# Residual block: group norm, two quantised convolutions with batch norm, skip

A Trainium2 kernel in raw Bass, and a series of changes to it. Each change is traced through the code, then its result is given.

The 32 images of 64 channels are handled as 16 pairs, two images on the 128 partitions. In each of two phases ScalarE and VectorE build high and low parts of the normalised input, TensorE convolves them with nine taps into PSUM in four rounds a pair, and VectorE gathers batch statistics. In the last part the pairs of `TWO_PASS` are finished in SBUF by ScalarE and VectorE. The pairs of `RING` go through PSUM: ScalarE seeds a bank, TensorE adds a term through a diagonal matrix, and VectorE applies the maximum and adds `x`; the two pairs of `AGAIN` are convolved again first. SP issues the loads and stores, Pool makes coefficients and diagonal matrices, and counted semaphores order all engines.

## The inputs

The reference program's inputs, by name, type and shape:

~~~text
x: float32 [32, 64, 56, 56]
L0_conv_w1: float32 [64, 64, 3, 3]
L0_conv_b1: float32 [64]
L0_conv_gamma1: float32 [64]
L0_conv_beta1: float32 [64]
L0_conv_w2: float32 [64, 64, 3, 3]
L0_conv_b2: float32 [64]
L0_conv_gamma2: float32 [64]
L0_conv_beta2: float32 [64]
~~~

## The kernel

This version passes the check below. Parts that the changes do not touch are left out, as marked.

~~~python
from contextlib import ExitStack
import concourse.bass as bass
from concourse import mybir
F32 = mybir.dt.float32
F16 = mybir.dt.float16
BF16 = mybir.dt.bfloat16
U32 = mybir.dt.uint32
ALU = mybir.AluOpType
ACT = mybir.ActivationFunctionType
AX = mybir.AxisListType
P = 128
GN_EPS = 1e-5
BN_EPS = 1e-5
QMAX = 127.0
ROUND = 12582912.0
GN_SCALE = 512.0
GN_GAIN = GN_SCALE * 2.0 ** 0.5
BN_SCALE = 64.0
def conv_block_kernel(nc, x, w1, b1, g1, be1, w2, b2, g2, be2, out):
    NIMG, C, H, W = x.shape
    assert C == 64 and H == 56 and W == 56 and NIMG == 32
    NP = NIMG // 2
    PIX = H * W
    J = H // 2
    KB = J + 1
    AREA = 2 * KB * W
    RB = 7
    CH = RB * W
    NQ = J // RB
    NT = C * 9
    RES = 13
    SPILL = NP - RES
    LEAD = 2
    NJ = 2
    NPC = 5
    BUF = (0, 1, 2, 1)
    GN_CHUNK = 8 * W
    NGN = PIX // GN_CHUNK
    PAIR2 = [*range(SPILL, NP), *range(SPILL)]
    SLOT2 = [t + SPILL if t < RES - SPILL else t - (RES - SPILL) for t in range(NP)]
    IN_PSUM = 1
    AGAIN = (7, 10)
    RELOADED = NP - 1
    ORDER3 = (SPILL, NP - 1, *range(SPILL + 1, SPILL + 6), 0, SPILL + 6, SPILL + 7, 1, *range(SPILL + 8, NP - 1), 2)
    assert sorted(ORDER3) == list(range(NP))
    PAIR3 = [PAIR2[t] for t in ORDER3]
    SLOT3 = [None if u == IN_PSUM or u in AGAIN else SLOT2[ORDER3[5 if u == RELOADED else u]] for u in range(NP)]
    FREE = SLOT2[NP - 1]
    TWO_PASS = (0, 5, 6, 8, 9)
    RING = [u for u in range(NP) if u not in TWO_PASS]
    CUTS0 = [0, CH, 2 * CH, 4 * CH, 6 * CH, PIX]
    PARTS0 = len(CUTS0) - 1
    STORES = [PARTS0, 2, 2, 2, 1, 2, 2, 2, 2, 2, 2, 1, 1, 1, 2, 4]
    STRIP = AREA - PIX
    EARLY = RES * STRIP
    IN_STRIPS = 5
    CUTS2 = {u: (0, EARLY if u == IN_STRIPS else PIX // 2, PIX) for u in TWO_PASS}
    ACT_MADE = [*((t, j) for t in range(3) for j in range(1, 4)), (4, None)]
    SUMMED = [(4, 0), (4, 2), (4, 3)] + [(t, q) for t in range(5, 13) for q in (1, 0, 2, 3)] + [(13, 0), (13, 2), (14, 0), (14, 2), (15, 0)]
    BN_PLAN = {4: [(0, 0)], 5: [(0, 1), (0, 2)], 6: [(0, 3), (1, 0)], 7: [(1, 1), (1, 2)], 8: [(1, 3), (2, 0)],
               9: [(2, 1), (2, 2)], 10: [(2, 3), (3, 0)], 11: [(3, 1), (3, 2)], 12: [(3, 3)],
               14: [(4, 1), (13, 1), (13, 3), (14, 1)], 15: [(14, 3), (15, 1), (15, 2), (15, 3)]}
    BN_ORDER = [[r for t in sorted(BN_PLAN) for r in BN_PLAN[t]], [(t, q) for t in range(NP) for q in range(NQ)]]
    BN_GROUPS = ((16, 23, 24), (16, 32, 48, 60, 63, 64))
    assert sorted([*SUMMED, *BN_ORDER[0]]) == BN_ORDER[1]
    SPILL_AT = (6, 8, 10)
    LOAD_BEHIND = {0: (5,), 1: (6,), 2: (7, 8), 3: (9, 10), 4: (11,), 5: (12,)}
    with ExitStack() as ctx:
        def sb(name, shape, dt):
            return ctx.enter_context(nc.sbuf_tensor(name, shape, dt))
        def psum(name, shape, dt):
            return ctx.enter_context(nc.psum_tensor(name, shape, dt))
        def sem(name):
            return ctx.enter_context(nc.semaphore(name))
        y1_spill = nc.dram_tensor("y1_spill", [SPILL, P, AREA], F32, kind="Internal").ap()
        y2_spill = nc.dram_tensor("y2_spill", [P, PIX], F32, kind="Internal").ap()
# ... lines 77 to 80 left out
        def part(n):
            nonlocal used
            used += n
            assert used <= AREA
            return xa[:, used - n:used]
# ... lines 86 to 106 left out
        def carve(n):
            nonlocal small_used
            small_used += n
            assert small_used <= P
            return small[:, small_used - n:small_used]
# ... lines 112 to 182 left out
        bn_sd_ready = [sem(f"bn_sd_ready{n}") for n in (1, 2)]
        bn_coef_ready = [sem(f"bn_coef_ready{n}") for n in (1, 2)]
        halo_done = sem("halo_done")
        y1_spilled = [sem(f"y1_spilled{n}") for n in range(SPILL)]
        y1_loaded = [sem(f"y1_loaded{n}") for n in range(SPILL)]
        y2_spilled = sem("y2_spilled")
        strips_loaded = sem("strips_loaded")
        y2_loaded = sem("y2_loaded")
        skip_coef = sem("skip_coef")
        again_coef = sem("again_coef")
        x3_loaded = [sem(f"x3_loaded{u}") for u in range(NP)]
        first_affine_ready = sem("first_affine_ready")
        two_affine_ready = sem("two_affine_ready")
        diag_clear = sem("diag_clear")
        skip_diag_ready = sem("skip_diag_ready")
        scale_diag_ready = sem("scale_diag_ready")
        part_diag_ready = sem("part_diag_ready")
        kept_warm = sem("kept_warm")
# ... lines 201 to 215 left out
        A1, B1, A2, B2 = bn_w[:, 0, 8:9], bn_w[:, 0, 9:10], bn_w[:, 1, 8:9], bn_w[:, 1, 9:10]
        def pair_view(t, i):
            return t[2 * i:2 * i + 2].rearrange("n c h w -> (n c) (h w)")
        def piece(ap, ph, j):
            flat = lambda a: a.rearrange("p s r w -> p s (r w)")
            if ph == 0:
# ... lines 222 to 226 left out
            return [flat(v[:, :, first:stop])]
        def whole(ap, ph):
            return ap[:, 0:PIX] if ph == 0 else ap
        def slot_of(ph, t):
            return slots[:, (t % RES) if ph == 0 else SLOT2[t]]
        def hi_of(t):
            return split[:, t % 2, 0]
        def lo_of(t):
            return split[:, t % 2, 1]
        def round_rows(slot, ph, q):
            if ph == 0:
                v = slot.rearrange("p (s m) -> p s m", s=2)[:, :, W:]
            else:
                v = slot[:, 0:PIX].rearrange("p (s m) -> p s m", s=2)
            return v[:, :, q * CH:(q + 1) * CH]
        def slot3(u):
            return slots[:, SLOT3[u]]
# ... lines 244 to 253 left out
        def bank_of(ph, t, q, a):
            if (ph, t, q) == (1, NP - 1, NQ - 1):
                return conv_ps[:, NQ - 1, a]
            return conv_ps[:, BUF[q], a]
        def rounds_of(ap, first, stop):
            return ap.rearrange("p (s m) -> p s m", s=2)[:, :, first * CH:stop * CH]
        def banked(ap, u, k):
            if u == IN_PSUM or u in AGAIN:
                return rounds_of(ap, k, k + 1)
            return ap[:, 2 * k * CH:2 * (k + 1) * CH].rearrange("p (s m) -> p s m", s=2)
        def sums_in(k):
            return conv_ps[:, k, :, 0:CH]
        def out_of(u):
            return x3[u] if u == IN_PSUM or u in AGAIN else slot3(u)[:, 0:PIX]
        def again_sums1(q):
            return conv_ps[:, 0, :, 0:CH + W] if q == 0 else sums_in(q)
        def again_rows2(ap, q):
            v = ap.rearrange("p (s r m) -> p s r m", s=2, m=W)
            first = 0 if q == 0 else RB * q + 1
            return v[:, :, first:RB * q + RB + 1].rearrange("p s r m -> p s (r m)")
        def half_of(u, k):
            return slice(CUTS2[u][k], CUTS2[u][k + 1])
        def strips(ap):
            return ap.rearrange("p (s m) -> p s m", s=RES)
        def nth(u, k):
            return NQ * RING.index(u) + k + 1
        def first_two(u):
            return PARTS0 + 2 * (TWO_PASS.index(u) - 1)
        bn_flat = bn_tup[:, :, :].rearrange("p n c -> p (n c)")
        skip_diag, scale_diag = small[:, :], bn_flat[:, 0:P]
# ... lines 284 to 286 left out
        def _(sp):
            for n in range(NGN):
                cols = slice(n * GN_CHUNK, (n + 1) * GN_CHUNK)
                sp.dma_start(slots[:, 0, cols], pair_view(x, 0)[:, cols]).then_inc(x0_loaded[n], 16)
            def load_in_quarters(t):
                n = PIX // 4
                for k in range(4):
                    sp.dma_start(slots[:, t, k * n:(k + 1) * n], pair_view(x, t)[:, k * n:(k + 1) * n]).then_inc(x_loaded[t], 16)
            for t in range(1, 4):
                load_in_quarters(t)
            sp.wait_ge(round_done[0], 1)
            load_in_quarters(4)
            for t in range(NP):
# ... lines 300 to 310 left out
                if t in SPILL_AT:
                    n = SPILL_AT.index(t)
                    sp.wait_ge(bn_seen[0], BN_ORDER[0].index((n, NQ - 1)) + 1)
                    sp.dma_start(y1_spill[n], slots[:, n]).then_inc(y1_spilled[n], 16)
                if t - 1 in SPILL_AT:
                    n = SPILL_AT.index(t - 1)
                    sp.wait_ge(y1_spilled[n], 16)
                    sp.dma_start(slots[:, n, 0:PIX], pair_view(x, RES + n)).then_inc(x_loaded[RES + n], 16)
            for t in range(SPILL):
                sp.wait_ge(evacuated[1], NQ * (t + 1))
            sp.dma_start(y2_spill, slots[:, SLOT2[SPILL - 1], 0:PIX]).then_inc(y2_spilled, 16)
            for t in range(SPILL):
                sp.wait_ge(evacuated[1], NQ * (t + SPILL + 1))
                sp.wait_ge(bn_seen[1], NQ * (t + 1))
                if t == SPILL - 1:
                    sp.wait_ge(y2_spilled, 16)
                sp.dma_start(slots[:, SLOT2[NP - SPILL + t]], y1_spill[t]).then_inc(y1_loaded[t], 16)
            def load(u):
                first = EARLY if u == IN_STRIPS else 0
                sp.dma_start(x3[u][:, first:], pair_view(x, PAIR3[u])[:, first:]).then_inc(x3_loaded[u], 16)
            def wait_stored(u):
                sp.wait_ge(stored[u], 16 * STORES[u])
            def wait_out(u):
                if u in TWO_PASS:
                    sp.wait_ge(two_out, first_two(u) + 2)
                else:
                    sp.wait_ge(ring_out, nth(u, NQ - 1))
            sp.wait_ge(evacuated[1], NQ * (2 * SPILL + 1))
            sp.wait_ge(lo_ready[1], NQ)
            load(3)
            sp.wait_ge(lo_ready[1], NQ * NP)
            load(0)
            sp.dma_start(slots[:, :, PIX:AREA], strips(pair_view(x, PAIR3[IN_STRIPS])[:, 0:EARLY])).then_inc(strips_loaded, 16)
            sp.wait_ge(round_done[1], NQ * (NP - 1))
            load(1)
            sp.wait_ge(round_done[1], NQ * NP)
            load(2)
            def store_first():
                for k in range(PARTS0):
                    cols = slice(CUTS0[k], CUTS0[k + 1])
                    sp.wait_ge(two_out, k + 1)
                    sp.dma_start(pair_view(out, PAIR3[0])[:, cols], out_of(0)[:, cols]).then_inc(stored[0], 16)
                    sp.dma_start(x3[4][:, cols], pair_view(x, PAIR3[4])[:, cols]).then_inc(x3_loaded[4], 16)
            def store_two_pass(u):
                for k in range(2):
                    cols = half_of(u, k)
                    sp.wait_ge(two_out, first_two(u) + k + 1)
                    sp.dma_start(pair_view(out, PAIR3[u])[:, cols], out_of(u)[:, cols]).then_inc(stored[u], 16)
            def store_ring(u):
                n = NQ // STORES[u]
                for first in range(0, NQ, n):
                    sp.wait_ge(ring_out, nth(u, first + n - 1))
                    if u == IN_PSUM or u in AGAIN:
                        view = lambda ap: rounds_of(ap, first, first + n)
                    else:
                        view = lambda ap: ap[:, 2 * first * CH:2 * (first + n) * CH]
                    sp.dma_start(view(pair_view(out, PAIR3[u])), view(out_of(u))).then_inc(stored[u], 16)
            store_first()
            store_ring(1)
# ... lines 370 to 387 left out
            sp.wait_ge(y2_spilled, 16)
            sp.dma_start(slot3(RELOADED)[:, 0:PIX], y2_spill).then_inc(y2_loaded, 16)
            store_ring(7)
            wait_out(7)
# ... lines 392 to 406 left out
        def _(pool):
            def evacuation_scale(n):
                pool.wait_ge(qscale_ready, n + 1)
                nc.gpsimd.tensor_scalar(evac_scale[:, n:n + 1], qscale[:, n:n + 1],
                                        1.0 / (GN_SCALE, BN_SCALE)[n], None, ALU.mult).then_inc(evac_scale_ready, 1)
                pool.wait_ge(evac_scale_ready, n + 1)
            nc.gpsimd.memset(identf, 0.0).then_inc(consts_set, 1)
            pool.wait_ge(consts_set, 1)
            nc.gpsimd.memset(ones, 1.0).then_inc(consts_set, 1)
            nc.gpsimd.memset(wmat[1][:, :, :], 0.0).then_inc(consts_set, 1)
# ... lines 417 to 419 left out
            nc.gpsimd.memset(pos_round, ROUND).then_inc(consts_set, 1)
            pool.wait_ge(consts_set, 7)
            evacuation_scale(0)
            pool.wait_ge(eye_made, 1)
            for a in range(4):
                rows = slice(32 * a, 32 * a + 32)
                for h in range(2):
                    cols = slice(C * h + 32 * (a % 2), C * h + 32 * (a % 2) + 32)
                    nc.gpsimd.tensor_scalar(bn_avg[rows, cols], eye[rows, :], 0.5 / (NP * NQ), None,
                                            ALU.mult).then_inc(averages_made, 1)
                    pool.wait_ge(averages_made, 2 * a + h + 1)
            STEPS = 7
            for t in range(NJ, NP):
                m = t % 2
                base = STEPS * (t - NJ)
                tmp = lambda c: gn_tmp[:, m, c:c + 1]
                pool.wait_ge(gn_swapped, t + 1)
                nc.gpsimd.tensor_tensor(tmp(0), gn_mv[:, m, 0:1], gn_swap[:, m, 0:1], ALU.subtract).then_inc(gn_pool, 1)
                nc.gpsimd.tensor_tensor(gn_sum[:, m, :], gn_mv[:, m, :], gn_swap[:, m, :], ALU.add).then_inc(gn_pool, 1)
                pool.wait_ge(gn_pool, base + 1)
                nc.gpsimd.tensor_scalar(tmp(1), tmp(0), tmp(0), 0.5, ALU.mult, ALU.mult).then_inc(gn_pool, 1)
                pool.wait_ge(gn_pool, base + 3)
                nc.gpsimd.tensor_scalar(tmp(2), gn_sum[:, m, 1:2], tmp(1), 2 * GN_EPS, ALU.add, ALU.add).then_inc(gn_pool, 1)
                pool.wait_ge(gn_pool, base + 4)
                nc.gpsimd.tensor_tensor(tmp(3), tmp(2), neg_half, ALU.pow).then_inc(gn_pool, 1)
                pool.wait_ge(gn_pool, base + 5)
                nc.gpsimd.tensor_scalar(tmp(4), tmp(3), tmp(3), tmp(2), ALU.mult, ALU.mult).then_inc(gn_pool, 1)
                pool.wait_ge(gn_pool, base + 6)
                nc.gpsimd.tensor_scalar(tmp(5), tmp(4), -0.5 * GN_GAIN, 1.5 * GN_GAIN, ALU.mult, ALU.add).then_inc(gn_pool, 1)
                pool.wait_ge(gn_pool, base + 7)
                nc.gpsimd.tensor_tensor(gn_s_all[:, t:t + 1], tmp(5), tmp(3), ALU.mult).then_inc(gn_scale_ready, 1)
                pool.wait_ge(gn_scale_ready, t - NJ + 1)
                nc.gpsimd.tensor_scalar(gn_b_all[:, t:t + 1], gn_s_all[:, t:t + 1], gn_sum[:, m, 0:1], -0.5, ALU.mult,
                                        ALU.mult).then_inc(gn_coef_ready, 1)
            evacuation_scale(1)
            pool.wait_ge(wmat_ready, 2)
            pool.wait_ge(round_done[0], NQ * NP)
            nc.gpsimd.memset(skip_diag, 0.0).then_inc(diag_clear, 1)
            pool.wait_ge(diag_clear, 1)
            pool.wait_ge(skip_coef, 1)
            for h in range(2):
                half = slice(C * h, C * h + C)
                nc.gpsimd.tensor_scalar(skip_diag[half, half], bn_avg[half, half], skip_s[half, PAIR3[IN_PSUM]:PAIR3[IN_PSUM] + 1],
                                        2.0 * NP * NQ, ALU.mult, ALU.mult).then_inc(skip_diag_ready, 1)
            pool.wait_ge(skip_diag_ready, 2)
            pool.wait_ge(bn_sums[1], len(BN_GROUPS[1]))
            nc.gpsimd.memset(bn_flat, 0.0).then_inc(diag_clear, 1)
            pool.wait_ge(diag_clear, 2)
            pool.wait_ge(skip_coef, 3)
            for h in range(2):
                half = slice(C * h, C * h + C)
                nc.gpsimd.tensor_scalar(scale_diag[half, half], bn_avg[half, half], A2[half], 2.0 * NP * NQ, ALU.mult,
                                        ALU.mult).then_inc(scale_diag_ready, 1)
            pool.wait_ge(scale_diag_ready, 2)
            for h in range(2):
                half = slice(C * h, C * h + C)
                nc.gpsimd.tensor_scalar(part_diag[half, half], bn_avg[half, half], 2.0 * NP * NQ / GN_SCALE, None,
                                        ALU.mult).then_inc(part_diag_ready, 1)
        @block.scalar
        def _(sc):
# ... lines 480 to 484 left out
            def affine(ph, t):
                if ph == 0:
                    return ACT.Identity, gn_b_all[:, t:t + 1], gn_s_all[:, t:t + 1]
                return ACT.Relu, B1, A1
            def wait_source(ph, t):
                if ph == 0:
                    sc.wait_ge(gn_coef_ready, t + 1)
                elif t >= NP - SPILL:
                    sc.wait_ge(y1_loaded[t - (NP - SPILL)], 16)
                else:
                    sc.wait_ge(halo_done, 32 * (PAIR2[t] + 1))
            def hi_whole(ph, t):
                func, bias, scale = affine(ph, t)
                wait_source(ph, t)
                nc.scalar.activation(whole(hi_of(t), ph), whole(slot_of(ph, t), ph), func, bias=bias,
                                     scale=scale).then_inc(hi_ready[ph], NQ)
            def hi_piece(ph, t, j):
                func, bias, scale = affine(ph, t)
                if j == 0:
                    wait_source(ph, t)
                for h, a in zip(piece(hi_of(t), ph, j), piece(slot_of(ph, t), ph, j)):
                    ins = nc.scalar.activation(h, a, func, bias=bias, scale=scale)
                ins.then_inc(hi_ready[ph], 1)
            def hi_and_act(t, j):
                hi_piece(0, t, j)
                func, bias, scale = affine(0, t)
                for a in piece(slot_of(0, t), 0, j):
                    ins = nc.scalar.activation(a, a, func, bias=bias, scale=scale)
                ins.then_inc(act_ready, 1)
            def act_whole(t):
                func, bias, scale = affine(0, t)
                a = whole(slot_of(0, t), 0)
                nc.scalar.activation(a, a, func, bias=bias, scale=scale).then_inc(act_ready, 1)
# ... lines 518 to 536 left out
            def sum_squares(t, q):
                if (t, q) in SUMMED:
                    n = SUMMED.index((t, q))
                    if n >= 2:
                        sc.wait_ge(squared, n - 1)
                    nc.scalar.activation(squares[n % 2], conv_ps[:, BUF[q], :, 0:CH], ACT.Square, bias=par[:, 0:1],
                                         scale=evac_scale[:, 0:1], accum_out=ysums[:, 1, n:n + 1]).then_inc(squared, 1)
            def weight_round(n):
                sc.wait_ge(inverse_ready, n + 1)
                nc.scalar.activation(wraw[n], wraw[n], ACT.Identity, bias=pos_round,
                                     scale=wstat[0:C, n + 2:n + 3]).then_inc(rounded, 1)
            def weight_quantise(n, first, stop):
                if first == 0:
                    sc.wait_ge(rounded, n + 1)
                nc.scalar.activation(wq[n][:, first:stop], wraw[n].rearrange("o (i t) -> o t i", t=9)[:, first:stop], ACT.Identity,
                                     bias=neg_round).then_inc(quantised, 1)
            def gn_sqrt(t):
                sc.wait_ge(gn_var_ready, t + 1)
                nc.scalar.activation(gn_sd[:, :], gn_tmp[:, t % 2, 2:3], ACT.Sqrt).then_inc(gn_sd_ready, 1)
# ... lines 556 to 618 left out
            def bn_sqrt(ph):
                sc.wait_ge(bn_var_ready[ph], 1)
                nc.scalar.activation(bn_sd[:, ph:ph + 1], bn_w[:, ph, 3:4], ACT.Sqrt, scale=-1.0).then_inc(bn_sd_ready[ph], 1)
# ... lines 622 to 639 left out
            bn_sqrt(1)
            def first_affine(k):
                y = out_of(0)[:, CUTS0[k]:CUTS0[k + 1]]
                nc.scalar.activation(y, y, ACT.Identity, bias=skip_b[:, PAIR3[0]:PAIR3[0] + 1],
                                     scale=A2).then_inc(first_affine_ready, 1)
            def two_affine(u, k):
                y = out_of(u)[:, half_of(u, k)]
                nc.scalar.activation(y, y, ACT.Identity, bias=skip_b[:, PAIR3[u]:PAIR3[u] + 1],
                                     scale=A2).then_inc(two_affine_ready, 1)
            def seed_last(k):
                nc.scalar.activation(sums_in(k), sums_in(k), ACT.Identity, bias=bn_w[:, 1, 11:12],
                                     scale=bn_w[:, 1, 10:11]).then_inc(seeded, 1)
            def seed(u, k):
                if k == 0:
                    sc.wait_ge(x3_loaded[u], 16 * (PARTS0 if u == 4 else 1))
                sc.wait_ge(ring_out, nth(u, k) - NQ)
                i = PAIR3[u]
                nc.scalar.activation(sums_in(k), banked(x3[u], u, k), ACT.Identity, bias=skip_b[:, i:i + 1],
                                     scale=skip_s[:, i:i + 1]).then_inc(seeded, 1)
            def again_affine(r):
                i = PAIR3[AGAIN[r]]
                return again_w[:, 3 + r:4 + r], gn_s_all[:, i:i + 1]
            def make_act1(r):
                bias, scale = again_affine(r)
                sc.wait_ge(again_coef, len(AGAIN))
                sc.wait_ge(x3_loaded[AGAIN[r]], 16)
                if r == 0:
                    sc.wait_ge(ring_out, nth(2, NQ - 1))
                else:
                    sc.wait_ge(stored[4], 16 * STORES[4])
                nc.scalar.activation(again_fp32[r], x3[AGAIN[r]], ACT.Identity, bias=bias, scale=scale).then_inc(again_act1, 1)
            def make_hi1(r):
                bias, scale = again_affine(r)
                u = (IN_PSUM, 3)[r]
                sc.wait_ge(stored[u], 16 * STORES[u])
                nc.scalar.activation(again1[r][:, 0], x3[AGAIN[r]], ACT.Identity, bias=bias, scale=scale).then_inc(again_hi1, 1)
            def make_act2(r, q):
                sc.wait_ge(again_coef, len(AGAIN) + 2)
                if q == 0:
                    sc.wait_ge(again_lo1, r + 1)
                if (r, q) == (1, 0):
                    sc.wait_ge(two_out, first_two(IN_STRIPS) + 1)
                sc.wait_ge(again_conv1, NQ * r + q + 1)
                src = again_sums1(q)
                nc.scalar.activation(again_rows2(again2[r][:, 0], q), src, ACT.Relu, bias=again_w[:, 1:2],
                                     scale=again_w[:, 0:1]).then_inc(again_hi2, 1)
                nc.scalar.activation(src, src, ACT.Identity, bias=again_w[:, 1:2], scale=again_w[:, 0:1]).then_inc(again_act2, 1)
            def seed_again(r, q):
                sc.wait_ge(again_coef, len(AGAIN) + 3)
                sc.wait_ge(again_conv2, NQ * r + q + 1)
                nc.scalar.activation(sums_in(q), sums_in(q), ACT.Identity, bias=again_w[:, 2:3],
                                     scale=bn_w[:, 1, 10:11]).then_inc(seeded, 1)
# ... lines 692 to 737 left out
        def _(dve):
            def chain(semaphore):
                n = 0
                def step(ins):
                    nonlocal n
                    n += 1
                    ins.then_inc(semaphore, 1)
                    dve.wait_ge(semaphore, n)
                return step
# ... lines 747 to 759 left out
            def weight_absmax(n):
                dve.wait_ge(weights_loaded[n], 16)
                setup_step(nc.vector.tensor_reduce(wabs[0:C, n:n + 1], wraw[n], AX.X, ALU.max, apply_absolute_value=True))
                dve.wait_ge(consts_set, 7)
                nc.vector.tensor_scalar(wabsb, ones[0:C, :], wabs[0:C, n:n + 1], None, ALU.mult).then_inc(absmax_ready, 1)
            def weight_scale(n):
                dve.wait_ge(absmax_spread, n + 1)
                setup_step(nc.vector.tensor_reduce(wstat[:, n:n + 1], spread_ps, AX.X, ALU.max))
                nc.vector.tensor_scalar(qscale[:, n:n + 1], wstat[:, n:n + 1], 1.0 / QMAX, None, ALU.mult).then_inc(qscale_ready, 1)
                dve.wait_ge(qscale_ready, n + 1)
                nc.vector.reciprocal(wstat[:, n + 2:n + 3], qscale[:, n:n + 1]).then_inc(inverse_ready, 1)
# ... lines 771 to 782 left out
            def conv1_matrix():
                dve.wait_ge(transposed, 1)
                nc.vector.tensor_copy(wmat[0][:, :, :].rearrange("p t o -> p (t o)"), wt_ps[:, 0:NT]).then_inc(wmat_ready, 1)
            def conv2_matrix():
                dve.wait_ge(transposed, 2)
                nc.vector.tensor_scalar(wmat[1][:, :, :].rearrange("p t o -> p (t o)"), wt_ps[:, 0:NT], pow2[:, 0:1], None,
                                        ALU.mult).then_inc(wmat_ready, 1)
            def gn_stats(t, first=0, stop=NGN):
                m = t % 2
                if first == 0:
                    if t >= 1:
                        dve.wait_ge(x_loaded[t], 64 if t < RES else 16)
                    if t >= 2:
                        dve.wait_ge(gn_aggregated, t - 1)
# ... lines 797 to 829 left out
            def apart(ph, t, j):
                return (t < 2 and j == 0) if ph == 0 else t == 0
            def area_of(ph, t, j):
                if apart(ph, t, j):
                    return slots[:, RES - 1] if ph == 0 else xa
                return slot_of(ph, t)
# ... lines 836 to 860 left out
            def act_and_lo(ph, t, j=None):
                act(ph, t, j)
                lo(ph, t, j)
            bn_steps = [chain(s) for s in bn_step]
            taken = [0, 0]
            def bn_stats(ph, *rounds):
                for t, q in rounds:
                    n = taken[ph]
                    assert BN_ORDER[ph][n] == (t, q)
                    g = sum(n >= stop for stop in BN_GROUPS[ph])
                    first = BN_GROUPS[ph][g - 1] if g else 0
                    if n == first and g:
                        dve.wait_ge(bn_sums[ph], g)
                    last = (ph, t, q) == (0, NP - 1, NQ - 1)
                    raw = last or (ph, t) == (1, NP - 1)
                    if raw:
                        dve.wait_ge(round_done[ph], NQ * t + q + 1)
                        dve.wait_ge(evac_scale_ready, ph + 1)
                        rows = [bank_of(ph, t, q, s)[:, 0:CH] for s in range(2)]
                    else:
                        dve.wait_ge(evacuated[ph], NQ * t + q + 1)
                        rows = [round_rows(slot_of(ph, t), ph, q)[:, s] for s in range(2)]
                    for s in range(2):
                        if last and s == 1:
                            ins.then_inc(half_seen, 1)
                            dve.wait_ge(half_taken, 1)
                        ins = nc.vector.bn_stats(bn_tup[:, 2 * (n - first) + s, :], rows[s])
                    ins.then_inc(bn_seen[ph], 1)
                    taken[ph] += 1
                    if n + 1 == BN_GROUPS[ph][g]:
                        bn_accumulate(ph, first, n + 1, raw)
            def bn_accumulate(ph, first, stop, raw):
                step = bn_steps[ph]
                mean, second = bn_mv[:, 0:1], bn_mv[:, 1:2]
# ... lines 895 to 908 left out
            def bn_add_summed():
                step = bn_steps[0]
                dve.wait_ge(evacuated[0], NQ * (NP - 1) + 1)
                dve.wait_ge(squared, len(SUMMED))
                step(nc.vector.tensor_reduce(ytotal, ysums, AX.X, ALU.add))
                step(nc.vector.scalar_tensor_tensor(out=bn_acc[0][:, :], in0=ytotal, scalar=0.5 / CH, in1=bn_acc[0][:, :],
                                                    op0=ALU.mult, op1=ALU.add))
            def bn_coefficients(ph):
                step = chain(bn_chain[ph])
                v = lambda c: bn_w[:, ph, c:c + 1]
                mean, neg_mean, neg_var, root = v(0), v(4), v(3), v(5)
                half_gamma, beta = bn_affine[:, ph, 0:1], bn_affine[:, ph, 1:2]
                dve.wait_ge(bn_combined[ph], 1)
                step(nc.vector.tensor_copy(bn_w[:, ph, 0:2], combined_ps))
                step(nc.vector.scalar_tensor_tensor(out=v(2), in0=mean, scalar=mean, in1=v(1), op0=ALU.mult, op1=ALU.subtract))
                nc.vector.tensor_scalar(neg_var, v(2), 0.0, BN_EPS, ALU.min, ALU.subtract).then_inc(bn_var_ready[ph], 1)
                step(nc.vector.tensor_scalar(neg_mean, mean, -1.0, None, ALU.mult))
                dve.wait_ge(bn_sd_ready[ph], 1)
                step(nc.vector.reciprocal(root, bn_sd[:, ph:ph + 1]))
                nc.vector.tensor_tensor(v(7), root, half_gamma, ALU.mult)
                step(nc.vector.scalar_tensor_tensor(out=v(6), in0=root, scalar=root, in1=neg_var, op0=ALU.mult, op1=ALU.mult))
                step(nc.vector.scalar_tensor_tensor(out=v(8), in0=v(6), scalar=3.0, in1=v(7), op0=ALU.add, op1=ALU.mult))
                shift = nc.vector.scalar_tensor_tensor(out=v(9), in0=v(8), scalar=neg_mean, in1=beta, op0=ALU.mult, op1=ALU.add)
                if ph == 0:
                    shift.then_inc(bn_coef_ready[0], 1)
                else:
                    nc.vector.tensor_scalar(v(10), v(8), evac_scale[:, 1:2], None, ALU.mult)
                    step(shift)
                    nc.vector.tensor_scalar(skip_b[:, :], gn_b_all[:, :], v(9), None, ALU.add).then_inc(skip_coef, 1)
                    dve.wait_ge(skip_coef, 3)
                    nc.vector.tensor_scalar(again_w[:, 2:3], v(8), par[:, 3:4], v(9), ALU.mult, ALU.add).then_inc(again_coef, 1)
                    i = PAIR3[IN_PSUM]
                    nc.vector.tensor_scalar(v(11), v(8), par[:, 3:4], skip_b[:, i:i + 1], ALU.mult, ALU.add).then_inc(last_affine, 1)
            def skip_coefficients():
                for r, u in enumerate(AGAIN):
                    i = PAIR3[u]
                    nc.vector.tensor_copy(again_w[:, 3 + r:4 + r], gn_b_all[:, i:i + 1]).then_inc(again_coef, 1)
                nc.vector.tensor_scalar(again_w[:, 0:1], A1, evac_scale[:, 0:1], None, ALU.mult).then_inc(again_coef, 1)
                nc.vector.tensor_scalar(again_w[:, 1:2], A1, par[:, 0:1], B1, ALU.mult, ALU.add).then_inc(again_coef, 1)
                dve.wait_ge(again_coef, len(AGAIN))
                nc.vector.tensor_scalar(skip_s[:, :], gn_s_all[:, :], 1.0 / GN_SCALE, None, ALU.mult).then_inc(skip_coef, 1)
                nc.vector.tensor_scalar(gn_b_all[:, :], gn_b_all[:, :], 1.0 / GN_SCALE, None, ALU.mult).then_inc(skip_coef, 1)
                dve.wait_ge(skip_coef, 2)
            make_identities()
            for n in range(2):
                setup_step(nc.vector.memset(bn_acc[n][:, :], 0.0))
# ... lines 955 to 1045 left out
                    skip_coefficients()
                if t + 1 < NP:
                    act_and_lo(1, t + 1)
                bn_stats(1, (t, 0), (t, 1), (t, 2))
            bn_stats(1, (NP - 1, 3))
            bn_coefficients(1)
            def in_two(u, cols):
                xs, y = x3[u][:, cols], out_of(u)[:, cols]
                return (slots[:, :, PIX:AREA], strips(y)) if u == IN_STRIPS and cols.start == 0 else (xs, y)
            def sum_and_add(u, cols, affine_ready, n):
                xs, y = in_two(u, cols)
                dve.wait_ge(affine_ready, n)
                nc.vector.scalar_tensor_tensor(out=y, in0=xs, scalar=skip_s[:, PAIR3[u]:PAIR3[u] + 1], in1=y, op0=ALU.mult,
                                               op1=ALU.add).then_inc(two_summed, 1)
            def relu_and_add(u, cols, n):
                xs, y = in_two(u, cols)
                dve.wait_ge(two_summed, n)
                nc.vector.scalar_tensor_tensor(out=y, in0=y, scalar=0.0, in1=xs, op0=ALU.max, op1=ALU.add).then_inc(two_out, 1)
            def two_pass(u, step):
                k = step // 2
                n = first_two(u) + k + 1
                if (u, step) == (IN_STRIPS, 0):
                    dve.wait_ge(strips_loaded, 16)
                elif step == (2 if u == IN_STRIPS else 0):
                    dve.wait_ge(x3_loaded[u], 16)
                if step % 2 == 0:
                    sum_and_add(u, half_of(u, k), two_affine_ready, n - PARTS0)
                else:
                    relu_and_add(u, half_of(u, k), n)
            def finish(u, k):
                dve.wait_ge(skip_added, nth(u, k))
                nc.vector.scalar_tensor_tensor(out=banked(out_of(u), u, k), in0=sums_in(k), scalar=0.0, in1=banked(x3[u], u, k),
                                               op0=ALU.max, op1=ALU.add).then_inc(ring_out, 1)
            def again_low1(r):
                dve.wait_ge(again_act1, r + 1)
                dve.wait_ge(again_hi1, r + 1)
                nc.vector.tensor_tensor(again1[r][:, 1], again_fp32[r], again1[r][:, 0], ALU.subtract).then_inc(again_lo1, 1)
            def again_low2(r, q):
                dve.wait_ge(again_hi2, NQ * r + q + 1)
                dve.wait_ge(again_act2, NQ * r + q + 1)
                nc.vector.scalar_tensor_tensor(out=again_rows2(again2[r][:, 1], q), in0=again_sums1(q), scalar=0.0,
                                               in1=again_rows2(again2[r][:, 0], q), op0=ALU.max,
                                               op1=ALU.subtract).then_inc(again_lo2, 1)
            dve.wait_ge(x3_loaded[0], 16)
            for k in range(PARTS0):
                cols = slice(CUTS0[k], CUTS0[k + 1])
                sum_and_add(0, cols, first_affine_ready, k + 1)
                relu_and_add(0, cols, k + 1)
            for u in (1, 2, 3):
                dve.wait_ge(x3_loaded[u], 16)
                for k in range(NQ):
                    finish(u, k)
            dve.wait_ge(x3_loaded[4], 16 * PARTS0)
            finish(4, 0)
            finish(4, 1)
# ... lines 1101 to 1113 left out
            for u in range(11, NP):
                dve.wait_ge(x3_loaded[u], 16)
                for k in range(NQ):
                    finish(u, k)
        @block.tensor
        def _(pe):
            def keep_warm(n, count):
                for _ in range(count):
                    nc.tensor.matmul(conv_ps[:, 0, 0, 0:CH], wmat[n][:, 0:2, :].rearrange("p t o -> p (t o)"),
                                     wmat[n][:, :, :].rearrange("p t o -> p (t o)")[:, 0:CH], start=True, stop=True)
            def spread_absmax(n):
                pe.wait_ge(absmax_ready, n + 1)
                nc.tensor.transpose(spread_ps, wabsb, identf).then_inc(absmax_spread, 1)
# ... lines 1127 to 1133 left out
            TAPS = ((1, 1), (1, 0), (1, 2), (0, 1), (0, 0), (0, 2), (2, 1), (2, 0), (2, 2))
            def one_tile(ph, t, n, part, q, a, b, last):
                ky, kx = TAPS[n]
                src = part[C * a:C * a + C, t % 2]
# ... lines 1138 to 1196 left out
            def bn_combine(ph):
                pe.wait_ge(averages_made, 8)
                pe.wait_ge(bn_sums[ph], len(BN_GROUPS[ph]) - 1)
                if ph == 1:
                    pe.wait_ge(bn_seen[1], NQ * NP)
                nc.tensor.matmul(combined_ps, bn_avg[:, :], bn_acc[ph][:, :], start=ph == 0, stop=False, skip_group_check=ph == 1)
                pe.wait_ge(bn_sums[ph], len(BN_GROUPS[ph]))
                nc.tensor.matmul(combined_ps, bn_avg[:, :], bn_mv[:, :], start=False, stop=True,
                                 skip_group_check=ph == 1).then_inc(bn_combined[ph], 1)
            pe.wait_ge(evacuated[0], NQ * NP - 3)
            pe.wait_ge(squared, len(SUMMED))
            pe.wait_ge(wmat_ready, 2)
            keep_warm(1, 16)
# ... lines 1210 to 1216 left out
            bn_combine(1)
            pe.wait_ge(bn_sums[1], len(BN_GROUPS[1]))
            for _ in range(40):
                mm = nc.tensor.matmul(conv_ps[:, NQ - 1, 1, CH + 8:512], wmat[1][:, 0:2, :].rearrange("p t o -> p (t o)"),
# ... lines 1221 to 1223 left out
            def add_skip(u):
                pe.wait_ge(skip_diag_ready, 2)
                pe.wait_ge(x3_loaded[u], 16)
                for k in range(NQ):
                    pe.wait_ge(seeded, nth(u, k))
                    xs = banked(x3[u], u, k)
                    for h in range(2):
                        mm = nc.tensor.matmul(sums_in(k)[:, h], skip_diag, xs[:, h], start=False, stop=True, skip_group_check=True)
                    mm.then_inc(skip_added, 1)
            def add_sums(u):
                pe.wait_ge(scale_diag_ready, 2)
                if u == RELOADED:
                    pe.wait_ge(y2_loaded, 16)
                for k in range(NQ):
                    pe.wait_ge(seeded, nth(u, k))
                    ys = banked(out_of(u), u, k)
                    for h in range(2):
                        mm = nc.tensor.matmul(sums_in(k)[:, h], scale_diag, ys[:, h], start=False, stop=True, skip_group_check=True)
                    mm.then_inc(skip_added, 1)
            def add_parts(r, q):
                pe.wait_ge(part_diag_ready, 2)
                pe.wait_ge(seeded, nth(AGAIN[r], q))
                for h in range(2):
                    for part in range(2):
# ... lines 1248 to 1250 left out
            def again_tile1(r, q, part, n, a, b, last):
# ... lines 1252 to 1255 left out
                whole_bank = conv_ps[C * b:C * b + C, q, a, 0:CH + W].rearrange("p (r w) -> p r w", w=W)
                bank = whole_bank[:, 1:] if q == 0 else whole_bank[:, :RB]
                top = J * b + RB * q + ky - 1
                r0 = 1 if b == 0 and q == 0 and ky == 0 else 0
                r1 = RB - 1 if b == 1 and q == NQ - 1 and ky == 2 else RB
                mm = nc.tensor.matmul(bank[:, r0:r1, w0:w1], lhs, rows[:, top + r0:top + r1, w0 + kx - 1:w1 + kx - 1],
                                      start=n == 0 and part == 0, stop=last)
                if q == 0:
                    other = (J if b == 0 else J - 1) + ky - 1
                    mm = nc.tensor.matmul(whole_bank[:, 0, w0:w1], lhs, rows[:, other, w0 + kx - 1:w1 + kx - 1], start=False,
                                          stop=last, skip_group_check=True)
                return mm
            def again_tile2(r, q, part, n, a, b, last):
                ky, kx = TAPS[n]
                w0, w1 = max(0, 1 - kx), min(W, W + 1 - kx)
# ... lines 1271 to 1273 left out
                top = RB * q + ky
                r0 = 1 if a == 0 and q == 0 and ky == 0 else 0
                r1 = RB
                if a == 1 and q == NQ - 1 and ky == 2:
# ... lines 1278 to 1283 left out
            def again_round1(r, q):
                pe.wait_ge(again_hi1, r + 1)
                pe.wait_ge(ring_out, nth((4, AGAIN[0])[r], q))
                for part in range(2):
                    if part == 1:
# ... lines 1289 to 1323 left out
_INS = ['x', 'L0_conv_w1', 'L0_conv_b1', 'L0_conv_gamma1', 'L0_conv_beta1',
        'L0_conv_w2', 'L0_conv_b2', 'L0_conv_gamma2', 'L0_conv_beta2']
def kernel(**inputs):
# ... lines 1327 to 1332 left out
    for name in _INS:
        a = _np.ascontiguousarray(inputs[name])
        arrays[f"in_{name}_dram"] = a
        args.append(nc.dram_tensor(f"in_{name}_dram", a.shape, _mybir.dt.from_np(a.dtype), kind="ExternalInput").ap())
    shape = inputs["x"].shape
    args.append(nc.dram_tensor("out_0_dram", shape, _mybir.dt.float32, kind="ExternalOutput").ap())
# ... lines 1339 to 1342 left out
~~~

## The check

Each version is built for the chip and then run in the instruction-level simulator with its race detector on. The run must end, and the outputs must be finite and agree with the reference within bounds. A version can fail by a data race (a PSUM bank conflict among them), a semaphore race, a deadlock, NaN or inf, wrong values, a read of memory that it has not written, or a refusal by the build. The simulator fills memory that was never written with NaN and refuses most reads of bytes that still belong to an earlier tile.

## Change 1, to the kernel above

~~~diff
--- before.py
+++ after.py
@@ -651,7 +651,7 @@
                                      scale=bn_w[:, 1, 10:11]).then_inc(seeded, 1)
             def seed(u, k):
                 if k == 0:
-                    sc.wait_ge(x3_loaded[u], 16 * (PARTS0 if u == 4 else 1))
+                    sc.wait_ge(x3_loaded[u], 16 * (PARTS0 if u == 3 else 1))
                 sc.wait_ge(ring_out, nth(u, k) - NQ)
                 i = PAIR3[u]
                 nc.scalar.activation(sums_in(k), banked(x3[u], u, k), ACT.Identity, bias=skip_b[:, i:i + 1],
@@ -663,15 +663,11 @@
                 bias, scale = again_affine(r)
                 sc.wait_ge(again_coef, len(AGAIN))
                 sc.wait_ge(x3_loaded[AGAIN[r]], 16)
-                if r == 0:
-                    sc.wait_ge(ring_out, nth(2, NQ - 1))
-                else:
-                    sc.wait_ge(stored[4], 16 * STORES[4])
+                sc.wait_ge(ring_out, nth(2, NQ - 1))
                 nc.scalar.activation(again_fp32[r], x3[AGAIN[r]], ACT.Identity, bias=bias, scale=scale).then_inc(again_act1, 1)
             def make_hi1(r):
                 bias, scale = again_affine(r)
-                u = (IN_PSUM, 3)[r]
-                sc.wait_ge(stored[u], 16 * STORES[u])
+                sc.wait_ge(stored[IN_PSUM], 16 * STORES[IN_PSUM])
                 nc.scalar.activation(again1[r][:, 0], x3[AGAIN[r]], ACT.Identity, bias=bias, scale=scale).then_inc(again_hi1, 1)
             def make_act2(r, q):
                 sc.wait_ge(again_coef, len(AGAIN) + 2)
~~~

The change moves the larger `x3_loaded` count in `seed` from `u == 4` to `u == 3`, and gives both values of `r` the same `ring_out` and `stored` waits in `make_act1` and `make_hi1`. Two things are to be checked: whether each `x3_loaded[u]` count awaited by `seed` is reached and covers the columns read, and whether `again_fp32[1]` and `again1[1]` overwrite only bytes whose earlier accesses have finished.

`load(3)` is one DMA over all columns of pair 3, because `first` is 0 for every `u` but `IN_STRIPS`, and it adds 16 to `x3_loaded[3]`. Pair 4 is the one that `store_first` loads in `PARTS0` = 5 DMAs of 16 each. `seed(3, 0)` now waits for 16 * 5 = 80 on a semaphore that stops at 16, so ScalarE stays there. Pair 3 is third in `RING`, so `nth(3, 0)` is 9. `seeded` stays at 8, `add_sums(3)` on TensorE waits for 9, `skip_added` stays at 8, `finish(3, 0)` on VectorE waits for 9, and `ring_out` stays at 8. SP's first store of pair 3 needs 10.

`seed(4, 0)` has the opposite fault: a count of 16 out of 80 does not cover the 784 columns it reads. It is met second, since ScalarE comes to it only after `seed(3, 0)`.

`make_act1(1)` and `make_hi1(1)` no longer wait for the stores of pairs 4 and 3. That loosens order but adds nothing to `x3_loaded[3]`, so the run cannot end.

Verdict: it deadlocks.

Result: the version deadlocked.

~~~text
DeadlockException: Deadlock detected!
simulate(): machine quiescent with 41 timeline(s) still parked — deadlock:
  core 0 I-1096: parked on SemWait { wait: SyncWait { sync_type: semaphore, id: 195, ant_name: Some("x3_loaded3"), wait_mode: sem_ge_imm, wait_value: Some(80), wait_reg: None }, receive_overhead_ns: 4 }
  core 0 I-12251: parked on DeviceAcquire { device: Engine { engine: PE, component: WAIT_STAGE }, role: OTHER, parts: DeviceParts { mask: 65535, mode: 0 } }
  core 0 I-12251: parked on SemWait { wait: SyncWait { sync_type: semaphore, id: 215, ant_name: Some("seeded"), wait_mode: sem_ge_imm, wait_value: Some(9), wait_reg: None }, receive_overhead_ns: 29 }
  core 0 I-12252: parked on DeviceAcquire { device: Engine { engine: PE, component: WAIT_STAGE }, role: OTHER, parts: DeviceParts { mask: 65535, mode: 0 } }
[cut]
~~~

## Change 2, to the kernel above

This one passes the check and is taken as given; later changes start from it.

~~~diff
--- before.py
+++ after.py
@@ -51,10 +51,7 @@
     CUTS0 = [0, CH, 2 * CH, 4 * CH, 6 * CH, PIX]
     PARTS0 = len(CUTS0) - 1
     STORES = [PARTS0, 2, 2, 2, 1, 2, 2, 2, 2, 2, 2, 1, 1, 1, 2, 4]
-    STRIP = AREA - PIX
-    EARLY = RES * STRIP
-    IN_STRIPS = 5
-    CUTS2 = {u: (0, EARLY if u == IN_STRIPS else PIX // 2, PIX) for u in TWO_PASS}
+    HALF = PIX // 2
     ACT_MADE = [*((t, j) for t in range(3) for j in range(1, 4)), (4, None)]
     SUMMED = [(4, 0), (4, 2), (4, 3)] + [(t, q) for t in range(5, 13) for q in (1, 0, 2, 3)] + [(13, 0), (13, 2), (14, 0), (14, 2), (15, 0)]
     BN_PLAN = {4: [(0, 0)], 5: [(0, 1), (0, 2)], 6: [(0, 3), (1, 0)], 7: [(1, 1), (1, 2)], 8: [(1, 3), (2, 0)],
@@ -186,7 +183,6 @@
         y1_spilled = [sem(f"y1_spilled{n}") for n in range(SPILL)]
         y1_loaded = [sem(f"y1_loaded{n}") for n in range(SPILL)]
         y2_spilled = sem("y2_spilled")
-        strips_loaded = sem("strips_loaded")
         y2_loaded = sem("y2_loaded")
         skip_coef = sem("skip_coef")
         again_coef = sem("again_coef")
@@ -271,10 +267,6 @@
             v = ap.rearrange("p (s r m) -> p s r m", s=2, m=W)
             first = 0 if q == 0 else RB * q + 1
             return v[:, :, first:RB * q + RB + 1].rearrange("p s r m -> p s (r m)")
-        def half_of(u, k):
-            return slice(CUTS2[u][k], CUTS2[u][k + 1])
-        def strips(ap):
-            return ap.rearrange("p (s m) -> p s m", s=RES)
         def nth(u, k):
             return NQ * RING.index(u) + k + 1
         def first_two(u):
@@ -326,8 +318,7 @@
                     sp.wait_ge(y2_spilled, 16)
                 sp.dma_start(slots[:, SLOT2[NP - SPILL + t]], y1_spill[t]).then_inc(y1_loaded[t], 16)
             def load(u):
-                first = EARLY if u == IN_STRIPS else 0
-                sp.dma_start(x3[u][:, first:], pair_view(x, PAIR3[u])[:, first:]).then_inc(x3_loaded[u], 16)
+                sp.dma_start(x3[u], pair_view(x, PAIR3[u])).then_inc(x3_loaded[u], 16)
             def wait_stored(u):
                 sp.wait_ge(stored[u], 16 * STORES[u])
             def wait_out(u):
@@ -340,7 +331,6 @@
             load(3)
             sp.wait_ge(lo_ready[1], NQ * NP)
             load(0)
-            sp.dma_start(slots[:, :, PIX:AREA], strips(pair_view(x, PAIR3[IN_STRIPS])[:, 0:EARLY])).then_inc(strips_loaded, 16)
             sp.wait_ge(round_done[1], NQ * (NP - 1))
             load(1)
             sp.wait_ge(round_done[1], NQ * NP)
@@ -353,7 +343,7 @@
                     sp.dma_start(x3[4][:, cols], pair_view(x, PAIR3[4])[:, cols]).then_inc(x3_loaded[4], 16)
             def store_two_pass(u):
                 for k in range(2):
-                    cols = half_of(u, k)
+                    cols = slice(k * HALF, (k + 1) * HALF)
                     sp.wait_ge(two_out, first_two(u) + k + 1)
                     sp.dma_start(pair_view(out, PAIR3[u])[:, cols], out_of(u)[:, cols]).then_inc(stored[u], 16)
             def store_ring(u):
@@ -643,7 +633,7 @@
                 nc.scalar.activation(y, y, ACT.Identity, bias=skip_b[:, PAIR3[0]:PAIR3[0] + 1],
                                      scale=A2).then_inc(first_affine_ready, 1)
             def two_affine(u, k):
-                y = out_of(u)[:, half_of(u, k)]
+                y = out_of(u)[:, k * HALF:(k + 1) * HALF]
                 nc.scalar.activation(y, y, ACT.Identity, bias=skip_b[:, PAIR3[u]:PAIR3[u] + 1],
                                      scale=A2).then_inc(two_affine_ready, 1)
             def seed_last(k):
@@ -677,8 +667,6 @@
                 sc.wait_ge(again_coef, len(AGAIN) + 2)
                 if q == 0:
                     sc.wait_ge(again_lo1, r + 1)
-                if (r, q) == (1, 0):
-                    sc.wait_ge(two_out, first_two(IN_STRIPS) + 1)
                 sc.wait_ge(again_conv1, NQ * r + q + 1)
                 src = again_sums1(q)
                 nc.scalar.activation(again_rows2(again2[r][:, 0], q), src, ACT.Relu, bias=again_w[:, 1:2],
@@ -1049,29 +1037,24 @@
                 bn_stats(1, (t, 0), (t, 1), (t, 2))
             bn_stats(1, (NP - 1, 3))
             bn_coefficients(1)
-            def in_two(u, cols):
+            def sum_and_add(u, k, cols, affine_ready, n):
                 xs, y = x3[u][:, cols], out_of(u)[:, cols]
-                return (slots[:, :, PIX:AREA], strips(y)) if u == IN_STRIPS and cols.start == 0 else (xs, y)
-            def sum_and_add(u, cols, affine_ready, n):
-                xs, y = in_two(u, cols)
                 dve.wait_ge(affine_ready, n)
                 nc.vector.scalar_tensor_tensor(out=y, in0=xs, scalar=skip_s[:, PAIR3[u]:PAIR3[u] + 1], in1=y, op0=ALU.mult,
                                                op1=ALU.add).then_inc(two_summed, 1)
-            def relu_and_add(u, cols, n):
-                xs, y = in_two(u, cols)
+            def relu_and_add(u, k, cols, n):
+                xs, y = x3[u][:, cols], out_of(u)[:, cols]
                 dve.wait_ge(two_summed, n)
                 nc.vector.scalar_tensor_tensor(out=y, in0=y, scalar=0.0, in1=xs, op0=ALU.max, op1=ALU.add).then_inc(two_out, 1)
             def two_pass(u, step):
                 k = step // 2
-                n = first_two(u) + k + 1
-                if (u, step) == (IN_STRIPS, 0):
-                    dve.wait_ge(strips_loaded, 16)
-                elif step == (2 if u == IN_STRIPS else 0):
+                cols, n = slice(k * HALF, (k + 1) * HALF), first_two(u) + k + 1
+                if step == 0:
                     dve.wait_ge(x3_loaded[u], 16)
                 if step % 2 == 0:
-                    sum_and_add(u, half_of(u, k), two_affine_ready, n - PARTS0)
+                    sum_and_add(u, k, cols, two_affine_ready, n - PARTS0)
                 else:
-                    relu_and_add(u, half_of(u, k), n)
+                    relu_and_add(u, k, cols, n)
             def finish(u, k):
                 dve.wait_ge(skip_added, nth(u, k))
                 nc.vector.scalar_tensor_tensor(out=banked(out_of(u), u, k), in0=sums_in(k), scalar=0.0, in1=banked(x3[u], u, k),
@@ -1089,8 +1072,8 @@
             dve.wait_ge(x3_loaded[0], 16)
             for k in range(PARTS0):
                 cols = slice(CUTS0[k], CUTS0[k + 1])
-                sum_and_add(0, cols, first_affine_ready, k + 1)
-                relu_and_add(0, cols, k + 1)
+                sum_and_add(0, k, cols, first_affine_ready, k + 1)
+                relu_and_add(0, k, cols, k + 1)
             for u in (1, 2, 3):
                 dve.wait_ge(x3_loaded[u], 16)
                 for k in range(NQ):
~~~

## Change 3, on top of change 2

~~~diff
--- before.py
+++ after.py
@@ -451,7 +451,6 @@
                 half = slice(C * h, C * h + C)
                 nc.gpsimd.tensor_scalar(skip_diag[half, half], bn_avg[half, half], skip_s[half, PAIR3[IN_PSUM]:PAIR3[IN_PSUM] + 1],
                                         2.0 * NP * NQ, ALU.mult, ALU.mult).then_inc(skip_diag_ready, 1)
-            pool.wait_ge(skip_diag_ready, 2)
             pool.wait_ge(bn_sums[1], len(BN_GROUPS[1]))
             nc.gpsimd.memset(bn_flat, 0.0).then_inc(diag_clear, 1)
             pool.wait_ge(diag_clear, 2)
~~~

The change removes the Pool engine's own wait on `skip_diag_ready` between the writes of `skip_diag` and the memset of `bn_flat`. Two things are to be checked: whether every reader of `skip_diag` is still ordered behind both of its writes, and whether the later Pool instructions on `bn_flat`, `scale_diag` and `part_diag` touch no bytes that those writes leave pending.

`skip_diag` is `small[:, :]`. Two Pool instructions write its diagonal blocks, each adding 1 to `skip_diag_ready`, and the reader `add_skip` begins with `pe.wait_ge(skip_diag_ready, 2)`. TensorE reads it behind both writes.

The next Pool instruction clears `bn_flat`, which is other memory than `small`, so no byte is shared. The GPSIMD page of the Trainium skill, however, states that consecutive Pool instructions are no barrier between the eight Q7 cores: each core goes on to the next instruction once its own share is done. The cores divide an instruction's partitions by 16 from its first row. The `h == 1` write covers rows 64 to 127 with cores 0 to 3, so core 0 has rows 64 to 79. The memset covers 128 rows, and there core 4 has rows 64 to 79.

Between the two stands `pool.wait_ge(bn_sums[1], len(BN_GROUPS[1]))`, a count of 6 over VectorE's statistics that says nothing of Pool's own write. Core 4 has no share in that write and can start the memset while core 0 still writes the same 16 partitions. Two cores then write them at once, which is a race.

Verdict: it fails with a data race.

Result: the version failed with a data race.

~~~text
RaceCondition: Serialization hazard (Pool instruction with Q7 core 0 writing SBUF partitions 64-79 then Pool instruction with Q7 core 4 writing SBUF partitions 64-79): the earlier instruction is Pool instruction #151 and engine Pool is only synchronized with Pool instructions through #149 when the current instruction issues; two Q7 cores both reading, or both writing, the same 16 SBUF partitions at the same time can corrupt data and hang the Pool engine (seen on trn2 hardware). Make the Pool engine wait for the earlier instruction's completion before it issues the current one.
Earlier instruction:
[cut]
~~~

## Change 4, on top of change 2

~~~diff
--- before.py
+++ after.py
@@ -460,7 +460,6 @@
                 half = slice(C * h, C * h + C)
                 nc.gpsimd.tensor_scalar(scale_diag[half, half], bn_avg[half, half], A2[half], 2.0 * NP * NQ, ALU.mult,
                                         ALU.mult).then_inc(scale_diag_ready, 1)
-            pool.wait_ge(scale_diag_ready, 2)
             for h in range(2):
                 half = slice(C * h, C * h + C)
                 nc.gpsimd.tensor_scalar(part_diag[half, half], bn_avg[half, half], 2.0 * NP * NQ / GN_SCALE, None,
@@ -933,7 +932,6 @@
                     nc.vector.tensor_copy(again_w[:, 3 + r:4 + r], gn_b_all[:, i:i + 1]).then_inc(again_coef, 1)
                 nc.vector.tensor_scalar(again_w[:, 0:1], A1, evac_scale[:, 0:1], None, ALU.mult).then_inc(again_coef, 1)
                 nc.vector.tensor_scalar(again_w[:, 1:2], A1, par[:, 0:1], B1, ALU.mult, ALU.add).then_inc(again_coef, 1)
-                dve.wait_ge(again_coef, len(AGAIN))
                 nc.vector.tensor_scalar(skip_s[:, :], gn_s_all[:, :], 1.0 / GN_SCALE, None, ALU.mult).then_inc(skip_coef, 1)
                 nc.vector.tensor_scalar(gn_b_all[:, :], gn_b_all[:, :], 1.0 / GN_SCALE, None, ALU.mult).then_inc(skip_coef, 1)
                 dve.wait_ge(skip_coef, 2)
@@ -1242,7 +1240,7 @@
                 r0 = 1 if b == 0 and q == 0 and ky == 0 else 0
                 r1 = RB - 1 if b == 1 and q == NQ - 1 and ky == 2 else RB
                 mm = nc.tensor.matmul(bank[:, r0:r1, w0:w1], lhs, rows[:, top + r0:top + r1, w0 + kx - 1:w1 + kx - 1],
-                                      start=n == 0 and part == 0, stop=last)
+                                      start=n == 0 and part == 0, stop=last and q > 0)
                 if q == 0:
                     other = (J if b == 0 else J - 1) + ky - 1
                     mm = nc.tensor.matmul(whole_bank[:, 0, w0:w1], lhs, rows[:, other, w0 + kx - 1:w1 + kx - 1], start=False,
~~~

The change removes Pool's wait on `scale_diag_ready` and the `again_coef` wait in `skip_coefficients`, and sets `stop=last and q > 0` on the main matmul of `again_tile1`. Two things are to be checked: whether the copies into `again_w` read `gn_b_all` before it is rescaled in place, and whether the accumulation groups of `again_tile1` at `q == 0` are closed before `again_sums1(0)` is read.

In `skip_coefficients` VectorE copies `gn_b_all[:, i:i + 1]` for pairs 7 and 10, columns 3 and 4, into `again_w`, each copy adding 1 to `again_coef`. Two writes of `again_w` and the write of `skip_s` follow. Then `gn_b_all[:, :]` is multiplied by `1.0 / GN_SCALE` in place, which overwrites columns 3 and 4. The deleted `dve.wait_ge(again_coef, len(AGAIN))` was the wait on those copies; the next one, on `skip_coef`, comes after the overwrite. The write of `gn_b_all` is unordered against the earlier read, a race. The read-after-write hazards that the Vector engine page of the Trainium skill measured vanish with one instruction between; here three or more stand there, but the check asks for a wait all the same.

At `q == 0` the main matmul in `again_tile1` now never carries `stop`; the matmul on row 0 still has `stop=last`. The PSUM page states that this flag has no observable effect on trn2. This place lies behind `ring_out` counts that follow `bn_coefficients(1)`, so the race is met first. Pool's two matrices are written on the same rows by the same cores.

Verdict: it fails with a data race.

Result: the version failed with a data race.

~~~text
RaceCondition: Single-core race (core 0)
WRITE(gn_b_all) without proper synchronization with prior op READ(gn_b_all) which is DVE instruction #345, but this WRITE is only synchronized with DVE instructions through #339.
Prior Instruction I-1870 : DVE TensorCopy out=[dt.float32@again_w_set+3:[[5, 128], [1, 1]]] in=[dt.float32@gn_b_all_set+3:[[16, 128], [1, 1]]]  update:S[again_coef]++1
Current Instruction I-1875 : DVE TensorScalarPtr out=[dt.float32@gn_b_all_set:[[16, 128], [1, 16]]] in=[dt.float32@gn_b_all_set:[[16, 128], [1, 16]], 0.001953125] op0=AluOpType.mult reverse0=False op1=AluOpType.bypass reverse1=False apply_transpose=False is_tensor_scalar_addr=False is_scalar_tensor_tensor=False is_tensor_tensor_scan=False negate_second_output=False  update:S[skip_coef]++1
~~~

## Change 5, on top of change 2

~~~diff
--- before.py
+++ after.py
@@ -460,7 +460,6 @@
                 half = slice(C * h, C * h + C)
                 nc.gpsimd.tensor_scalar(scale_diag[half, half], bn_avg[half, half], A2[half], 2.0 * NP * NQ, ALU.mult,
                                         ALU.mult).then_inc(scale_diag_ready, 1)
-            pool.wait_ge(scale_diag_ready, 2)
             for h in range(2):
                 half = slice(C * h, C * h + C)
                 nc.gpsimd.tensor_scalar(part_diag[half, half], bn_avg[half, half], 2.0 * NP * NQ / GN_SCALE, None,
~~~

The change removes the Pool engine's wait on `scale_diag_ready` between the writes of `scale_diag` and those of `part_diag`. Two things are to be checked: whether the `part_diag` writes neither read nor overwrite bytes that the `scale_diag` writes may still have pending, and whether every reader of `scale_diag` and `part_diag` on the tensor engine is ordered behind all the writes it needs.

Each of the two loops writes rows 0 to 63 at `h == 0` and rows 64 to 127 at `h == 1`. The `part_diag` writes read `bn_avg` and an immediate, so they take nothing from `scale_diag`. `add_sums` still reads `scale_diag` for pair 15, `RELOADED`, after pairs 7 and 10 of the ring have gone through `add_parts`; the two matrices therefore hold different bytes. The GPSIMD page of the Trainium skill warns that a Pool core may start the next instruction while another still writes. Here a write and a later write on the same rows have the same start and count, so the same core has the same partitions in both, and it takes them in order. Writes of different `h` share no partition. No core meets another's rows.

`add_sums` begins with `pe.wait_ge(scale_diag_ready, 2)` and `add_parts` with `pe.wait_ge(part_diag_ready, 2)`. Each semaphore gets one increment per half, on completion, so 2 means both halves. The clearing of `bn_flat` is still awaited through `diag_clear` 2 ahead of all four writes. Every reader stays behind the writes it needs.

Verdict: it passes the check.

Result: the version passed the check.
